# A change to a kernel

A Trainium2 kernel in raw Bass. Each change is traced through the code before it is run; then its result is given, and at the end why.

## The inputs

From the reference program:

~~~python
kernel_name = 'mk_gnn_resnorm_d1_gnn_r32_cd2db8'
_drawn_inputs = setup_inputs
def setup_inputs(seed: int=0):
    np.random.seed(seed)
    _w = jnp.asarray
    def _rec_inputs():
        import jax
        import jax.numpy as jnp
        _gk = jax.random.key(seed)
        x = -6.415e-05 + 1 * jax.random.normal(jax.random.fold_in(_gk, 1), (10000, 512), jnp.float32)
        src = jax.random.randint(jax.random.fold_in(_gk, 2), (5000,), 0, 10000, jnp.int32)
        dst = jnp.minimum((10000 * jax.random.uniform(jax.random.fold_in(_gk, 3), (5000,)) ** 2.0).astype(jnp.int32), 9999)
        _o = jnp.argsort(dst, stable=True)
        src = src[_o]
        dst = dst[_o]
        return (x, src, dst)
    x, src, dst = _rec_inputs()
    def _L0_gnn_setup():
        import jax, jax.numpy as jnp
        import numpy as np
        N, E, DM, H, DFF = (625, 20000, 512, 8, 64)
        DK = DM // H
        def _layernorm(x, g, b, eps=1e-05):
            mu = jnp.mean(x, axis=-1, keepdims=True)
            var = jnp.mean(jnp.square(x - mu), axis=-1, keepdims=True)
            return (x - mu) * jax.lax.rsqrt(var + eps) * g + b
        key = jax.random.key(seed)
        ks = jax.random.split(key, 12)
        s = 0.02
        h = jax.random.normal(ks[0], (N, DM), dtype=jnp.float32)
        src = jax.random.randint(ks[1], (E,), 0, N, dtype=jnp.int32)
        dst = jnp.sort(jax.random.randint(ks[2], (E,), 0, N, dtype=jnp.int32))
        return {'h': h, 'src': src, 'dst': dst, 'Wq': jax.random.normal(ks[3], (DM, DM), dtype=jnp.float32) * s, 'Wk': jax.random.normal(ks[4], (DM, DM), dtype=jnp.float32) * s, 'Wv': jax.random.normal(ks[5], (DM, DM), dtype=jnp.float32) * s, 'Wo': jax.random.normal(ks[6], (DM, DM), dtype=jnp.float32) * s, 'ln1_g': jnp.ones((DM,), jnp.float32), 'ln1_b': jnp.zeros((DM,), jnp.float32), 'ln2_g': jnp.ones((DM,), jnp.float32), 'ln2_b': jnp.zeros((DM,), jnp.float32), 'W1': jax.random.normal(ks[7], (DM, DFF), dtype=jnp.float32) * s, 'b1': jnp.zeros((DFF,), jnp.float32), 'W2': jax.random.normal(ks[8], (DFF, DM), dtype=jnp.float32) * s, 'b2': jnp.zeros((DM,), jnp.float32)}
    _L0_gnn_all = _L0_gnn_setup()
    _L0_gnn_in = {k: v for k, v in _L0_gnn_all.items() if k in ('Wq', 'Wk', 'Wv', 'Wo', 'ln1_g', 'ln1_b', 'ln2_g', 'ln2_b', 'W1', 'b1', 'W2', 'b2')}
    del _L0_gnn_all
    return {'x': x, 'src': src, 'dst': dst, 'L0_gnn_Wq': _L0_gnn_in['Wq'], 'L0_gnn_Wk': _L0_gnn_in['Wk'], 'L0_gnn_Wv': _L0_gnn_in['Wv'], 'L0_gnn_Wo': _L0_gnn_in['Wo'], 'L0_gnn_ln1_g': _L0_gnn_in['ln1_g'], 'L0_gnn_ln1_b': _L0_gnn_in['ln1_b'], 'L0_gnn_ln2_g': _L0_gnn_in['ln2_g'], 'L0_gnn_ln2_b': _L0_gnn_in['ln2_b'], 'L0_gnn_W1': _L0_gnn_in['W1'], 'L0_gnn_b1': _L0_gnn_in['b1'], 'L0_gnn_W2': _L0_gnn_in['W2'], 'L0_gnn_b2': _L0_gnn_in['b2']}
def setup_inputs(seed=0):
    import zlib
    import numpy as np
    out = dict(_drawn_inputs(seed))
    spreads = {'L0_gnn_ln1_g': (1.0, 0.2),
     'L0_gnn_ln1_b': (0.0, 0.1),
     'L0_gnn_ln2_g': (1.0, 0.2),
     'L0_gnn_ln2_b': (0.0, 0.1),
     'L0_gnn_b1': (0.0, 0.8),
     'L0_gnn_b2': (0.0, 0.1)}
    factors = {'L0_gnn_Wq': 8.0, 'L0_gnn_Wk': 8.0}
    for name, (base, spread) in spreads.items():
        noise = np.random.default_rng([zlib.crc32(name.encode()), seed]).standard_normal(out[name].shape)
        drawn = base * np.exp(spread * noise) if base else spread * noise
        out[name] = jnp.asarray(drawn.astype(out[name].dtype))
    for name, factor in factors.items():
        out[name] = (out[name] * factor).astype(out[name].dtype)
    return out
~~~

## The kernel

This version passes the check below. Parts that the changes do not touch are left out, as marked.

~~~python
from contextlib import ExitStack
import concourse.bass as bass
from concourse import mybir
F32 = mybir.dt.float32
F32R = mybir.dt.float32r
BF16 = mybir.dt.bfloat16
I32 = mybir.dt.int32
U32 = mybir.dt.uint32
ALU = mybir.AluOpType
ACT = mybir.ActivationFunctionType
HEADS = 8
EPS = 1e-5
# ... lines 13 to 35 left out
SLOTS = ["A", "B", "C", "D", "E0", "E1"]
JOBS = len(SLOTS)
FILLS = 4 + 4 + 2 * JOBS
def graph_attention(nc, x, src, dst, Wq, Wk, Wv, Wo, g1, be1, g2, be2, W1, b1, W2, b2, out):
    N, D = x.shape
    E = src.shape[0]
    DFF = W1.shape[1]
    P = 128
    KC = D // P
    HD = P // HEADS
    DK = D // HEADS
    ET = 125
    EG = KC * ET
    ROUNDS = E // EG
    NB = 2 * P
    TAIL = (N - (4 * ROUNDS - 1) * NB) // 2
    CT = E // ET
    CN = 8 * ROUNDS
    assert E == ROUNDS * EG and N <= 4 * ROUNDS * NB and TAIL > 0 and D == 512 and 2 * DFF == P
    ctx = ExitStack()
    with ctx:
        def sb(name, shape, dt=F32):
            return ctx.enter_context(nc.sbuf_tensor(name, shape, dt))
        def sem(name):
            return ctx.enter_context(nc.semaphore(name))
        ident = sb("ident", [P, P])
# ... lines 62 to 65 left out
        wo = [sb(f"wo_{n}", [P, KC, D], F32R) for n in ("hi", "lo")]
# ... lines 67 to 69 left out
        g2_all = sb("g2_all", [P, D])
# ... lines 71 to 74 left out
        eps_col = sb("eps_col", [P, 1])
        src_idx = sb("src_idx", [ET, CT], I32)
        dst_idx = sb("dst_idx", [ET, CT], I32)
        last_idx = sb("last_idx", [ET, CT], I32)
        node_idx = sb("node_idx", [P, CN], I32)
        src_now = sb("src_now", [ET, 4], I32)
        dst_now = sb("dst_now", [ET, 4], I32)
        last_now = sb("last_now", [ET, 4], I32)
        node_now = sb("node_now", [P, 8], I32)
        xs = sb("xs", [ET, 4, D])
        xd = sb("xd", [ET, 4, D])
        xT = [sb(f"xT_{n}", [P, KC, EG], F32R) for n in ("hi", "lo")]
        q = sb("q", [P, KC, D])
        qk = sb("qk", [P, EG])
        qk_m = sb("qk_m", [P, EG])
# ... lines 90 to 93 left out
        zs = sb("zs", [P, EG + 1])
        ex = sb("ex", [P, 2, EG])
        rz = sb("rz", [ET, 4, HEADS])
        rz_all = q[0:ET, 0, :].rearrange("p (t n) -> p t n", t=4)
        wgt = sb("wgt", [P, 2, EG])
        att = sb("att", [P, 2, EG])
        carry = sb("carry", [P, KC])
        aT = [sb(f"aT_{n}", [P, KC, EG], F32R) for n in ("hi", "lo")]
        xin = [sb(f"xin{n}", [P, 2, D]) for n in range(2)]
        xb = [sb(f"xb{n}", [P, 2, D]) for n in range(2)]
# ... lines 104 to 124 stand in the diff
        be1_row = xb[1][DFF:DFF + 1, 0, :]
        idx_raw = ex[:, :, :].rearrange("p a b -> p (a b)")[:, 0:3 * ET].bitcast(I32).rearrange("p (a b) -> p a b", a=3)
        idx_f = ex[:, :, :].rearrange("p a b -> p (a b)")[:, 512:512 + 3 * ET].rearrange("p (a b) -> p a b", a=3)
        OHT = 10
        oh_p = att[:, :, :].rearrange("p a b -> p (a b)").bitcast(BF16)[0:ET, 0:OHT * P].rearrange("p (t n) -> p t n", t=OHT)
        oh_c = wgt[:, :, :].rearrange("p a b -> p (a b)").bitcast(BF16)[0:ET, 0:OHT * CN].rearrange("p (t n) -> p t n", t=OHT)
        iota_n = qk[:, 0:P]
        iota_i = qk_m[:, 0:P].bitcast(I32)
# ... lines 133 to 144 left out
        src_picked dst_picked last_picked node_picked xs_loaded xd_loaded xin_loaded0 xin_loaded1
        mask_eq mask_done
        tr_filled xT_hi xT_lo nT_done pj_filled q_saved qk_part qk_acc qk_done score_done max_done max_carried
        decay_half decay_done weight_exp exp_done z_done z_carried zT_done rz_done rz_spread rzb_done beta_done alpha_done
# ... lines 149 to 155 stand in the diff
        for step in pe_steps:
            if step[:2] == "TX" or step.endswith(".T"):
                FILL[step] = fills
# ... lines 159 to 164 stand in the diff
            def one_round(i):
                for step in order:
# ... lines 167 to 171 left out
            if late:
                one_round(0)
                first = 1
# ... lines 175 to 184 left out
        def _(sp):
            def gate(name, value):
                sp.wait_ge(s[name], value)
                sp.sem_inc(s["gate_sp"], 1)
# ... lines 189 to 193 left out
            sp.dma_start(idx_raw[0:CT, 0, :], src.rearrange("(t e) -> t e", e=ET)).then_inc(s["idx_loaded"], 16)
            sp.dma_start(idx_raw[0:CT, 1, :], dst.rearrange("(t e) -> t e", e=ET)).then_inc(s["idx_loaded"], 16)
# ... lines 196 to 209 left out
            sp.dma_start(dst_row[:, 1:EG + 1], bcast_rows(dst, EG)).then_inc(s["row_loaded"], 16)
            sp.dma_start(w_stage["k"], Wk.rearrange("(k p) n -> p k n", p=P)).then_inc(s["wk_loaded"], 16)
            for tile, vec in ((g1_all, g1), (be2_all, be2), (g2_all, g2)):
                sp.dma_start(tile[:, :], bcast_rows(vec, D)).then_inc(s["all_loaded"], 16)
            wo_rows = Wo.rearrange("(h m d) n -> h d m n", h=HEADS, m=KC)
            for h in range(HEADS):
                sp.dma_start(w_stage["o"][HD * h:HD * h + HD, :, :], wo_rows[h]).then_inc(s["wo_loaded"], 16)
            sp.wait_ge(s["split_lo"], KC)
            sp.dma_start(w_stage["v"], Wv.rearrange("(k p) n -> p k n", p=P)).then_inc(s["wv_loaded"], 16)
            sp.wait_ge(s["b1_folded"], 1)
            sp.wait_ge(s["w1_done"], KC)
            for n in range(2):
# ... lines 222 to 228 stand in the diff
                load(1, 4 * i + 3, TAIL if last else P)
                if last:
# ... lines 231 to 235 left out
            with sp.Fori(0, ROUNDS - 1) as i:
# ... lines 237 to 239 left out
        def _(pool):
            def gate(name, value):
                pool.wait_ge(s[name], value)
                pool.sem_inc(s["gate_pool"], 1)
            pool.memset(idx_raw[0:64, 2, :], -1).then_inc(s["zero_set"], 1)
            pool.memset(dst_row[:, 0:1], -1).then_inc(s["zero_set"], 1)
            pool.memset(ident[:, :], 0.0).then_inc(s["ident_set"], 1)
# ... lines 247 to 252 left out
            pool.affine_select(out=heads, in_=heads, compare_op=ALU.is_ge, fill=0.0, base=0,
                               pattern=[[-HD, HEADS], [0, HD]], channel_multiplier=1).then_inc(s["head_set"], 1)
            pool.wait_ge(s["head_set"], 2)
            pool.affine_select(out=heads, in_=heads, compare_op=ALU.is_ge, fill=0.0, base=HD - 1,
                               pattern=[[HD, HEADS], [0, HD]], channel_multiplier=-1).then_inc(s["head_done"], 1)
            pool.iota(iota_i, pattern=[[1, P]], base=0, channel_multiplier=0).then_inc(s["iota_set"], 1)
            pool.iota(node_i.rearrange("p (b t) -> p b t", t=2), pattern=[[NB, CN // 2], [1, 2]], base=0,
                      channel_multiplier=2).then_inc(s["iota_set"], 1)
            pool.memset(eps_col[:, :], EPS).then_inc(s["init_done"], 1)
            pool.memset(mx[:, 0:1], 0.0).then_inc(s["init_done"], 1)
            pool.memset(zs[:, 0:1], 0.0).then_inc(s["init_done"], 1)
            pool.memset(carry[:, :], 0.0).then_inc(s["init_done"], 1)
            def pick(now, table, name, i, width, free=None):
                if free:
                    gate(*free)
                pool.tensor_copy(now[:, :], table[:, bass.ds(width * i, width)]).then_inc(s[name], 1)
            def gather(dest, index, name):
                pool.indirect_dma_start(dest, None, x, bass.IndirectOffsetOnAxis(ap=index.bitcast(U32), axis=0),
                                        bounds_check=N - 1, oob_is_err=False).then_inc(s[name], 16)
            def scatter(rows_ap, index, name):
                pool.indirect_dma_start(out, bass.IndirectOffsetOnAxis(ap=index.bitcast(U32), axis=0), rows_ap, None,
                                        bounds_check=N - 1, oob_is_err=False).then_inc(s[name], 16)
            def gather_group(which, i, first):
                now, table, rows_in, end = {"dst": (dst_now, dst_idx, xd, END["TXD3"]), "src": (src_now, src_idx, xs, END["TXS3"])}[which]
                loaded = "xd_loaded" if which == "dst" else "xs_loaded"
                pick(now, table, f"{which}_picked", i, 4, None if first else (loaded, 64 * i))
                gate(f"{which}_picked", i + 1)
                if not first:
                    gate("tr_filled", FILLS * (i - 1) + end)
                    if which == "dst":
                        gate("hx_done", 4 * i)
                        gate("xb_done", JOBS * i)
                for t in range(4):
                    gather(rows_in[:, t, :], now[:, t:t + 1], loaded)
            pool.wait_ge(s["idx_done"], 3)
            gather_group("dst", 0, first=True)
            gather_group("src", 0, first=True)
            def one_step(i, step):
                last = isinstance(i, int) and i == ROUNDS - 1
                if True:
                    def masks():
                        gate("mask_eq", i + 1)
                        gate("decay_done", i)
                        pool.tensor_scalar(far[:, :], nsame[:, :], FAR, -FAR, ALU.mult, ALU.add).then_inc(s["mask_done"], 1)
                        gate("mask_done", 2 * i + 1)
# ... lines 298 to 304 stand in the diff
                    elif step[0] == "K" and step != "K0":
                        m = int(step[1])
                        gate("qk_part", 4 * i + m + 1)
                        if m > 1:
                            gate("qk_acc", 3 * i + m - 1)
                        pool.tensor_tensor(qk[:, :], qk[:, :], qk_m[:, :], ALU.add).then_inc(s["qk_acc"], 1)
                    elif step == "S":
# ... lines 312 to 314 left out
                        pool.tensor_tensor(ex[:, 0, :], mx[:, 0:EG], far[:, :], ALU.add).then_inc(s["decay_half"], 1)
                        gate("decay_half", i + 1)
                        pool.tensor_tensor(ex[:, 0, :], ex[:, 0, :], mx[:, 1:EG + 1], ALU.subtract).then_inc(s["decay_done"], 1)
                        gate("decay_done", i + 1)
                        gate("weight_exp", i + 1)
                        pool.tensor_copy(mx[:, 0:1], mx[:, EG:EG + 1]).then_inc(s["max_carried"], 1)
# ... lines 321 to 324 left out
                    slot, what = step.split(".")
                    n = SLOTS.index(slot)
                    j = JOBS * i + n
                    edge = slot[0] == "E"
                    R = ET if edge else P
                    if what == "xb":
                        if not edge:
                            gate(f"xin_loaded{n % 2}", 16 * (2 * i + n // 2 + 1))
                        source = xd[:, 2 * n - 8:2 * n - 6, :] if edge else xin[n % 2]
                        gate("y_done", j)
                        pool.tensor_tensor(xb[n % 2][0:R, :, :], source[0:R, :, :],
# ... lines 336 to 361 stand in the diff
                act.wait_ge(s[name], value)
                act.sem_inc(s["gate_act"], 1)
            def by_head(ap, k):
                return ap[:, k, :].rearrange("p (h m d) -> p m h d", h=HEADS, m=KC)
            def split_hi(w, stage, loaded, permute):
                act.wait_ge(s[loaded], 16 if loaded != "wo_loaded" else 16 * HEADS)
                for k in range(KC):
                    dest = w[0][:, k, :]
# ... lines 370 to 372 left out
                    else:
                        act.activation(dest, stage[:, k, :], ACT.Copy).then_inc(s["split_hi"], 1)
# ... lines 375 to 380 left out
            def one_step(i, step):
                if True:
                    if step[:2] == "TX":
# ... lines 384 to 388 left out
                        act.activation(xT[0][:, int(step[3]), :], pT[FILL[step] % 2][:, 0:EG], ACT.Copy).then_inc(s["xT_hi"], 1)
                    elif step[0] == "Q":
# ... lines 391 to 397 stand in the diff
                        gate("weight_exp", i + 1)
                        act.activation(ex[:, :, :], ex[:, :, :], ACT.Exp).then_inc(s["exp_done"], 1)
                        act.preload_act_table(ACT.Sqrt)
                    elif step[0] == "V":
# ... lines 402 to 404 left out
                        act.activation(aT[0][:, m, :], att[:, m % 2, :], ACT.Copy).then_inc(s["a_hi"], 1)
                    if "." not in step:
                        return
                    slot, what = step.split(".")
                    n = SLOTS.index(slot)
                    j = JOBS * i + n
                    edge = slot[0] == "E"
# ... lines 412 to 431 stand in the diff
                            gate("tr_filled", FILLS * i + fill + 1)
                            gate("h_filled", j + 1)
                            act.activation(nT[:, 2 * half:2 * half + 2, 0:2 * R],
                                           pT[fill % 2][:, :].rearrange("p (a n) -> p a n", a=2)[:, :, 0:2 * R], ACT.Copy)\
                                .then_inc(s["nT_done"], 1)
                    elif what == "F1":
                        gate("h_filled", j + 2)
                        gate("f_filled", 2 * j)
# ... lines 440 to 451 stand in the diff
            def gate(name, value):
                dve.wait_ge(s[name], value)
                dve.sem_inc(s["gate_dve"], 1)
            def by_head(ap, k):
# ... lines 456 to 462 stand in the diff
            dve.tensor_copy(col_f[0:ET, :], turned[:, 2, :]).then_inc(s["last_flag"], 1)
            dve.wait_ge(s["last_flag"], 1)
            dve.tensor_tensor(part_f[0:ET, :], turned[:, 1, :], col_f[0:ET, :], ALU.is_equal).then_inc(s["last_flag"], 1)
            dve.wait_ge(s["last_flag"], 2)
            dve.scalar_tensor_tensor(last_idx[:, :], part_f[0:ET, :], float(SKIP), turned[:, 1, :], ALU.mult, ALU.add)\
                .then_inc(s["idx_done"], 1)
            splits = [0]
            def split_lo(w, stage, permute):
                for k in range(KC):
                    splits[0] += 1
                    dve.wait_ge(s["split_hi"], splits[0])
                    if permute:
                        view = lambda t: t[:, k, :].rearrange("p (m h d) -> p m h d", m=KC, h=HEADS)
                        for m in range(KC):
                            ins = dve.tensor_tensor(view(w[1])[:, m], by_head(stage, k)[:, m], view(w[0])[:, m].bitcast(F32), ALU.subtract)
                    else:
                        ins = dve.tensor_tensor(w[1][:, k, :], stage[:, k, :], w[0][:, k, :].bitcast(F32), ALU.subtract)
                    ins.then_inc(s["split_lo"], 1)
            dve.wait_ge(s["w1_loaded"], 64)
            for k in range(KC):
                dve.tensor_scalar(w1[:, k, :], w1_raw[:, k, :], g1_col[:, k:k + 1], None, ALU.mult).then_inc(s["w1_done"], 1)
# ... lines 484 to 486 left out
            dve.tensor_tensor(w2[DFF:DFF + 1, :], w2[DFF:DFF + 1, :], be1_row, ALU.add).then_inc(s["w2_done"], 1)
            dve.wait_ge(s["b1_folded"], 1)
            dve.tensor_tensor(b1_col[:, :], pF[0][0:DFF, 0:1], b1_col[:, :], ALU.add).then_inc(s["b1_done"], 1)
# ... lines 490 to 498 left out
            dve.tensor_tensor(col_f[0:ET, :], col_i[0:ET, :], low_i[0:ET, :], ALU.add).then_inc(s["digit_done"], 1)
            dve.wait_ge(s["digit_done"], 2)
            dve.wait_ge(s["iota_cast"], 1)
            for c in range(CT // OHT):
                if c:
                    dve.wait_ge(s["counted"], c)
                for oh, digit, width in ((oh_p, part_f, P), (oh_c, col_f, CN)):
                    dve.tensor_tensor(oh, iota_n[0:ET, 0:width].rearrange("p (a n) -> p a n", a=1).broadcast_to([ET, OHT, width]),
                                      digit[0:ET, OHT * c:OHT * c + OHT].rearrange("p (t a) -> p t a", a=1).broadcast_to([ET, OHT, width]),
                                      ALU.is_equal).then_inc(s["onehot"], 1)
            dve.wait_ge(s["counted"], CT // OHT)
            dve.tensor_scalar(has_edge, pS[:, 0:CN], 0.5, float(SKIP), ALU.is_gt, ALU.mult).then_inc(s["flag_done"], 1)
            dve.wait_ge(s["flag_done"], 1)
# ... lines 512 to 519 stand in the diff
                        gate("row_loaded", 16 * (i + 1))
                        gate("alpha_done", i)
                        dve.tensor_tensor(nsame[:, :], dst_row[:, 1:EG + 1], dst_row[:, 0:EG], ALU.is_equal).then_inc(s["mask_eq"], 1)
                    elif step[:2] == "TX":
                        k, fill = int(step[3]), FILL[step]
                        if step[:3] == "TXD":
                            gate("xT_hi", 2 * KC * i + k + 1)
# ... lines 527 to 530 left out
                        dve.tensor_tensor(xT[1][:, k, :], pT[fill % 2][:, 0:EG], xT[0][:, k, :].bitcast(F32), ALU.subtract)\
                            .then_inc(s["xT_lo"], 1)
                    elif step[0] == "K":
                        m = int(step[1])
                        gate("pj_filled", 16 * i + 4 + m + 1)
                        gate("q_saved", 4 * i + m + 1)
                        if m == 0:
# ... lines 538 to 544 stand in the diff
                        gate("mask_done", 2 * i + 2)
                        gate("max_carried", i)
                        dve.tensor_tensor_scan(mx[:, 1:EG + 1], far[:, :], pS[:, 0:EG], mx[:, 0:1], ALU.add, ALU.max)\
# ... lines 548 to 551 left out
                        dve.tensor_tensor(ex[:, 1, :], pS[:, 0:EG], mx[:, 1:EG + 1], ALU.subtract).then_inc(s["weight_exp"], 1)
# ... lines 553 to 555 left out
                        dve.tensor_tensor_scan(zs[:, 1:EG + 1], ex[:, 0, :], ex[:, 1, :], zs[:, 0:1], ALU.mult, ALU.add)\
                            .then_inc(s["z_done"], 1)
                        gate("z_done", i + 1)
# ... lines 559 to 565 stand in the diff
                        dve.tensor_copy(rz_all[:, :, :].rearrange("p t (h d) -> p (t h) d", h=HEADS),
                                        rz[:, :, :].rearrange("p t (h a) -> p (t h) a", a=1).broadcast_to([ET, 4 * HEADS, HD]))\
                            .then_inc(s["rz_spread"], 1)
                    elif step == "RZ":
                        gate("rzb_done", i + 1)
                        dve.tensor_tensor(ex[:, 1, :], pS[:, 0:EG], ex[:, 1, :], ALU.mult).then_inc(s["beta_done"], 1)
                        gate("beta_done", i + 1)
# ... lines 573 to 579 stand in the diff
                    n = SLOTS.index(slot)
                    j = JOBS * i + n
# ... lines 582 to 591 stand in the diff
                            gate("xr_done", j)
# ... lines 593 to 611 stand in the diff
                            gate("h_filled", j)
# ... lines 613 to 619 stand in the diff
                        gate("xr_done", j + 2)
                        gate("nm2_done", j)
                        for t in range(2):
                            gate("f_filled", 2 * j + t + 1)
# ... lines 624 to 637 stand in the diff
                        gate("t_done", j + 2)
                        inverse(2)
# ... lines 640 to 662 stand in the diff
                gate("carried", 4 * i)
                dve.tensor_tensor_scan(att[:, m % 2, :], ex[:, 0, :], wgt[:, m % 2, :], carry[:, m:m + 1], ALU.mult, ALU.add)\
                    .then_inc(s["scanned"], 1)
                gate("scanned", 4 * i + m + 1)
                dve.tensor_copy(carry[:, m:m + 1], att[:, m % 2, EG - 1:EG]).then_inc(s["carried"], 1)
                gate("a_hi", 4 * i + m + 1)
                gate("pj_filled", 16 * i)
                dve.tensor_tensor(aT[1][:, m, :], att[:, m % 2, :], aT[0][:, m, :].bitcast(F32), ALU.subtract)\
                    .then_inc(s["a_lo"], 1)
            run(dve, ORDER["dve"], one_step)
        @block.tensor
# ... lines 674 to 680 stand in the diff
            pe.wait_ge(s["w1_loaded"], 64)
            for k in range(KC):
                ins = pe.matmul(pF[0][0:DFF, 0:1], w1_raw[:, k, :], be1_col[:, k:k + 1], start=(k == 0), stop=(k == KC - 1))
            ins.then_inc(s["b1_folded"], 1)
            for c in range(CT // OHT):
                pe.wait_ge(s["onehot"], 2 * c + 2)
                for t in range(OHT):
                    ins = pe.matmul(pS[:, 0:CN], oh_p[:, t, :], oh_c[:, t, :], start=(c + t == 0), stop=(c == CT // OHT - 1 and t == OHT - 1))
                ins.then_inc(s["counted"], 1)
# ... lines 690 to 692 left out
            pe.wait_ge(s["w1_done"], KC)
            pe.wait_ge(s["w2_done"], 1)
            pe.wait_ge(s["node_done"], 1)
            pe.wait_ge(s["split_lo"], 4 * KC)
            def split_product(acc, left, right, n):
                for k in range(n):
                    for a, b in ((0, 0), (0, 1), (1, 0)):
                        ins = pe.matmul(acc, left(a, k), right(b, k), start=(k == 0 and a == b), stop=(k == n - 1 and a == 1))
                return ins
            def one_step(i, step):
                def bank_free(fill):
                    kind, count = READER[fill]
                    pe.wait_ge(s[kind], (2 * KC if kind == "xT_lo" else 2 * JOBS) * i + count)
                if True:
                    if step[:2] == "TX":
# ... lines 708 to 712 left out
                        for t in range(4):
                            ins = pe.transpose(pT[fill % 2][:, ET * t:ET * t + ET], rows_in[:, t, P * k:P * k + P], ident[0:ET, 0:ET])
                        ins.then_inc(s["tr_filled"], 1)
                    elif "." not in step and step[0] in "QKV":
                        m = int(step[1])
# ... lines 718 to 724 stand in the diff
                        pe.wait_ge(s["beta_done"], i)
# ... lines 726 to 737 stand in the diff
                    elif "." not in step and step[0] == "O":
# ... lines 739 to 745 stand in the diff
                    slot, what = step.split(".")
                    n = SLOTS.index(slot)
                    j = JOBS * i + n
# ... lines 749 to 755 stand in the diff
                            for c in range(2):
                                k = 2 * half + c
                                for t in range(2):
                                    ins = pe.transpose(pT[fill % 2][:, NB * c + R * t:NB * c + R * t + R], n1[n % 2][0:R, t, P * k:P * k + P], ident[0:R, 0:R])
                            ins.then_inc(s["tr_filled"], 1)
                    elif what == "F1":
                        pe.wait_ge(s["nT_done"], 2 * j + 2)
                        pe.wait_ge(s["x2_done"], 2 * j)
                        for k in range(KC):
                            ins = pe.matmul(pF[0][0:DFF, 0:2 * R], w1[:, k, :], nT[:, k, 0:2 * R], start=(k == 0), stop=(k == KC - 1))
                        ins.then_inc(s["h_filled"], 1)
                    elif what == "F2":
                        pe.wait_ge(s["h_done"], j + 1)
                        for t in range(2):
                            pe.matmul(pF[(t + 1) % 2][0:R, :], hT[:, R * t:R * t + R], w2[:, :], start=True, stop=True)\
                                .then_inc(s["f_filled"], 1)
            kinds, counts = [], {"xT_lo": 0, "nT_done": 0}
            for step in pe_steps:
                for _ in range(END[step] - FILL[step] if step in FILL else 0):
                    kinds.append("xT_lo" if step[0] == "T" else "nT_done")
            assert kinds[-2:] == ["nT_done"] * 2
            READER = [("nT_done", 0)] * 2
# ... lines 778 to 794 stand in the diff
        "L0_gnn_ln2_g", "L0_gnn_ln2_b", "L0_gnn_W1", "L0_gnn_b1", "L0_gnn_W2", "L0_gnn_b2"]
# ... lines 796 to 810 left out
~~~

## The check

Each version is built for the chip and then run in the instruction-level simulator with its race detector on. The run must end, and the outputs must be finite and agree with the reference within bounds. A version can fail by a data race, a semaphore race, a deadlock, NaN or inf, wrong values, a read of memory that it has not written, or a refusal by the build. The simulator fills memory that was never written with NaN and refuses most reads of bytes that still belong to an earlier tile.

## Change 1, to the kernel above

~~~diff
--- before.py
+++ after.py
@@ -104,21 +104,20 @@
         rows = sb("rows", [P, 12, D])
         n1 = [rows[:, 2 * n:2 * n + 2, :] for n in (0, 2)]
         x2 = [rows[:, 2 * n:2 * n + 2, :] for n in (1, 3)]
-        y, z = (rows[:, 2 * n:2 * n + 2, :] for n in (4, 5))
-        squares = sb("squares", [P, 2, D], BF16)
+        y = [rows[:, 2 * n:2 * n + 2, :] for n in (4, 5)]
+        squares = [None] + [sb(f"squares{n}", [P, 2, D], BF16) for n in (2, 3)]
         nT = sb("nT", [P, KC, NB])
         hT = sb("hT", [DFF + 1, NB])
         st = sb("st", [P, 2, 6])
-        mv = sb("mv", [P, 2, 2])
+        mv = [sb(f"mv{n}", [P, 2, 2]) for n in range(2)]
         sums = [None] + [sb(f"sums{n}", [P, 2]) for n in (2, 3)]
-        nmean = [None] + [sb(f"nmean{n}", [P, 2]) for n in (2, 3)]
         sq = [None] + [sb(f"sq{n}", [P, 2]) for n in (2, 3)]
-        sd = [sb(f"sd{n}", [P, 2]) for n in (1, 2, 3)]
-        rs = [sb(f"rs{n}", [P, 2]) for n in (1, 2, 3)]
+        nmean = [None] + [[sb(f"nmean{c}_{n}", [P, 2]) for n in range(2)] for c in (2, 3)]
+        sd = [[sb(f"sd{c}_{n}", [P, 2]) for n in range(2)] for c in (1, 2, 3)]
+        rs = [[sb(f"rs{c}_{n}", [P, 2]) for n in range(2)] for c in (1, 2, 3)]
         pT = [ctx.enter_context(nc.psum_tensor(f"pT{n}", [P, 512], F32)) for n in range(2)]
-        pP = [ctx.enter_context(nc.psum_tensor(f"pP{n}", [P, 512], F32)) for n in range(2)]
+        pP = [ctx.enter_context(nc.psum_tensor(f"pP{n}", [P, 512], F32)) for n in range(3)]
         pS = ctx.enter_context(nc.psum_tensor("pS", [P, 512], F32))
-        pZ = ctx.enter_context(nc.psum_tensor("pZ", [P, 512], F32))
         pF = [ctx.enter_context(nc.psum_tensor(f"pF{n}", [P, 512], F32)) for n in range(2)]
         w_stage = {"q": q[:, :, :], "k": rows[:, 0:4, :], "o": rows[:, 4:8, :], "v": q[:, :, :]}
         w1_raw = xin[0][:, 0, 0:KC * DFF].rearrange("p (k f) -> p k f", k=KC)
@@ -149,7 +148,7 @@
         weighted scanned carried a_hi a_lo
         hx_done st1_done mv1_done sd1_done rs1_done n1_done xb_done xr_done
         h_filled h_done f_filled x2_done nm2_done sq2_done sd2_done rs2_done t_done
-        y_done nm3_done sq3_done sd3_done rs3_done z_rows out_node out_edge""".split()
+        y_done nm3_done sq3_done sd3_done rs3_done z_rows out_node out_edge0 out_edge1""".split()
         s = {name: sem(name) for name in names}
         FILL, END, fills = {}, {}, 0
         pe_steps = [step for step in ORDER["pe"] if not step.endswith("-")] + [step[:-1] for step in ORDER["pe"] if step.endswith("-")]
@@ -159,6 +158,9 @@
                 fills += 2 if step.endswith(".T") else 1
                 END[step] = fills
         PLACE = {f"{kind}{m}": 4 * n + m for n, kind in enumerate("QKVO") for m in range(4)}
+        BANK = [n % 3 for n in range(15)] + [1]
+        def bank(step):
+            return pP[BANK[PLACE[step]]]
         def run(engine, order, one_step, keep_last=False):
             late = [step for step in order if step.endswith("-")]
             first, end = 0, ROUNDS - (1 if keep_last else 0)
@@ -222,7 +224,7 @@
                 sp.dma_start(xin[n][:, :, :], rows_of(n)).then_inc(s[f"xin_loaded{n}"], 16)
             def round_loads(i, last):
                 def load(n, block_no, parts=P):
-                    gate("n1_done", JOBS * i + n + 1)
+                    gate("n1_done", JOBS * i + n + 2)
                     gate("xb_done", JOBS * i + n + 1)
                     sp.dma_start(xin[n % 2][0:parts, :, :], rows_of(block_no, parts)).then_inc(s[f"xin_loaded{n % 2}"], 16)
                 load(0, 4 * i + 2)
@@ -298,7 +300,7 @@
                         pool.tensor_scalar(nsame[:, :], nsame[:, :], -1.0, 0.0, ALU.mult, ALU.add).then_inc(s["mask_done"], 1)
                     if step == "TXD":
                         masks()
-                        pick(last_now, last_idx, "last_picked", i, 4, ("out_edge", 64 * i))
+                        pick(last_now, last_idx, "last_picked", i, 4, ("out_edge1", 32 * i))
                         if isinstance(i, int) and i == 0:
                             pool.wait_ge(s["node_done"], 1)
                         pick(node_now, node_idx, "node_picked", i, 8, ("out_node", 128 * i))
@@ -336,26 +338,27 @@
                                            be2_all[0:R, :].rearrange("p (a d) -> p a d", a=1).broadcast_to([R, 2, D]), ALU.add)\
                             .then_inc(s["xb_done"], 1)
                     elif what == "xr":
-                        gate("n1_done", j + 1)
+                        gate("n1_done", j + 2)
                         gate("t_done", j)
                         gate("sq2_done", j)
                         pool.tensor_tensor(x2[n % 2][0:R, :, :], n1[n % 2][0:R, :, :],
                                            g1_all[0:R, :].rearrange("p (a d) -> p a d", a=1).broadcast_to([R, 2, D]), ALU.mult)\
                             .then_inc(s["xr_done"], 1)
                     elif what == "out":
-                        gate("z_rows", j + 1)
+                        gate("z_rows", j + 2)
                         gate("last_picked" if edge else "node_picked", i + 1)
                         for t in range(2):
                             if edge:
-                                scatter(z[0:R, t, :], last_now[:, 2 * (n - 4) + t:2 * (n - 4) + t + 1], "out_edge")
+                                scatter(y[n % 2][0:R, t, :], last_now[:, 2 * (n - 4) + t:2 * (n - 4) + t + 1], f"out_edge{n - 4}")
                             else:
-                                scatter(z[0:R, t, :], node_now[:, 2 * n + t:2 * n + t + 1], "out_node")
+                                scatter(y[n % 2][0:R, t, :], node_now[:, 2 * n + t:2 * n + t + 1], "out_node")
             pool.wait_ge(s["all_loaded"], 48)
             pool.wait_ge(s["node_done"], 1)
             pool.sem_inc(s["xr_done"], 1)
             run(pool, ORDER["pool"], one_step, keep_last=True)
             pool.wait_ge(s["out_node"], 128 * ROUNDS)
-            pool.wait_ge(s["out_edge"], 64 * ROUNDS)
+            pool.wait_ge(s["out_edge0"], 32 * ROUNDS)
+            pool.wait_ge(s["out_edge1"], 32 * ROUNDS)
         @block.scalar
         def _(act):
             def gate(name, value):
@@ -391,7 +394,7 @@
                         m = int(step[1])
                         gate("pj_filled", 16 * i + m + 1)
                         gate("rzb_done", i)
-                        act.activation(q[:, m, 0:EG], pP[m % 2][:, 0:EG], ACT.Copy).then_inc(s["q_saved"], 1)
+                        act.activation(q[:, m, 0:EG], bank(step)[:, 0:EG], ACT.Copy).then_inc(s["q_saved"], 1)
                     elif step == "S":
                         act.preload_act_table(ACT.Exp)
                         gate("decay_done", i + 1)
@@ -412,20 +415,20 @@
                     R = ET if edge else P
                     def deviation(c, var, scale):
                         gate(f"rs{c}_done", j)
-                        act.activation(sd[c - 1][0:R, :], var, ACT.Sqrt, bias=eps_col[0:R, :], scale=scale)\
+                        act.activation(sd[c - 1][n % 2][0:R, :], var, ACT.Sqrt, bias=eps_col[0:R, :], scale=scale)\
                             .then_inc(s[f"sd{c}_done"], 1)
-                    def squares_of(c, source, dest):
+                    def squares_of(c, source):
                         gate(f"nm{c}_done", j + 1)
-                        gate(f"sd{c}_done", j)
-                        for t in range(2):
-                            ins = act.activation(dest[0:R, t, :], source[0:R, t, :], ACT.Square,
-                                                 bias=nmean[c - 1][0:R, t:t + 1], accum_out=sq[c - 1][0:R, t:t + 1])
+                        gate(f"sd{c}_done", j + 1)
+                        for t in range(2):
+                            ins = act.activation(squares[c - 1][0:R, t, :], source[0:R, t, :], ACT.Square,
+                                                 bias=nmean[c - 1][n % 2][0:R, t:t + 1], accum_out=sq[c - 1][0:R, t:t + 1])
                         ins.then_inc(s[f"sq{c}_done"], 1)
                         gate(f"sq{c}_done", j + 1 + (c == 2))
                         deviation(c, sq[c - 1][0:R, :], 1.0 / D)
                     if what == "sd":
                         gate("mv1_done", 2 * j + 2)
-                        deviation(1, mv[0:R, :, 1], 1.0)
+                        deviation(1, mv[n % 2][0:R, :, 1], 1.0)
                     elif what == "T":
                         for half in range(2):
                             fill = FILL[step] + half
@@ -440,12 +443,13 @@
                         act.activation(hT[0:DFF, 0:2 * R], pF[0][0:DFF, 0:2 * R], ACT.Relu, bias=b1_col[:, :]).then_inc(s["h_done"], 1)
                     elif what == "sq":
                         gate("sq2_done", j + 1)
-                        squares_of(2, x2[n % 2], squares)
+                        squares_of(2, x2[n % 2])
                     elif what == "sq3":
-                        gate("out_edge", 64 * i + 32 * max(n - 4, 0))
-                        gate("out_node", 128 * i + 32 * min(n, 4))
-                        squares_of(3, y, z)
+                        gate("sq3_done", j)
+                        squares_of(3, y[n % 2])
             act.sem_inc(s["sq2_done"], 1)
+            for c in (1, 2, 3):
+                act.sem_inc(s[f"sd{c}_done"], 1)
             run(act, ORDER["act"], one_step)
         @block.vector
         def _(dve):
@@ -456,7 +460,7 @@
                 return ap[:, k, :].rearrange("p (h m d) -> p m h d", h=HEADS, m=KC)
             dve.wait_ge(s["idx_loaded"], 64)
             dve.tensor_copy(idx_f[0:CT, :, :], idx_raw[0:CT, :, :]).then_inc(s["idx_cast"], 1)
-            turned = pZ[0:ET, 0:3 * CT].rearrange("p (a t) -> p a t", a=3)
+            turned = pF[1][0:ET, 0:3 * CT].rearrange("p (a t) -> p a t", a=3)
             dve.wait_ge(s["idx_turned"], 1)
             dve.tensor_copy(src_idx[:, :], turned[:, 0, :]).then_inc(s["idx_done"], 1)
             dve.tensor_copy(dst_idx[:, :], turned[:, 1, :]).then_inc(s["idx_done"], 1)
@@ -512,8 +516,8 @@
             dve.tensor_tensor(node_idx[:, :], has_edge, node_i, ALU.add).then_inc(s["node_done"], 1)
             split_lo(wv, w_stage["v"], True)
             split_lo(wo, w_stage["o"], False)
-            dve.sem_inc(s["t_done"], 1)
-            dve.sem_inc(s["y_done"], 1)
+            for name in ("n1_done", "t_done", "y_done", "z_rows", "rs1_done", "rs2_done", "rs3_done"):
+                dve.sem_inc(s[name], 1)
             def one_step(i, step):
                 if True:
                     if step == "TXD":
@@ -538,7 +542,7 @@
                             gate("score_done", i)
                         else:
                             gate("qk_acc", 3 * i + m - 1)
-                        dve.tensor_tensor((qk if m == 0 else qk_m)[:, :], pP[m % 2][:, 0:EG], q[:, m, 0:EG], ALU.mult)\
+                        dve.tensor_tensor((qk if m == 0 else qk_m)[:, :], bank(step)[:, 0:EG], q[:, m, 0:EG], ALU.mult)\
                             .then_inc(s["qk_part"], 1)
                     elif step == "S":
                         gate("score_done", i + 1)
@@ -559,7 +563,7 @@
                         dve.tensor_copy(zs[:, 0:1], zs[:, EG:EG + 1]).then_inc(s["z_carried"], 1)
                     elif step == "ZT":
                         gate("zT_done", i + 1)
-                        dve.reciprocal(rz[:, :, :], pZ[0:ET, :].rearrange("p (t h d) -> p t h d", t=4, h=HEADS)[:, :, :, 0])\
+                        dve.reciprocal(rz[:, :, :], pS[0:ET, :].rearrange("p (t h d) -> p t h d", t=4, h=HEADS)[:, :, :, 0])\
                             .then_inc(s["rz_done"], 1)
                         gate("rz_done", i + 1)
                         gate("rzb_done", i)
@@ -573,7 +577,7 @@
                         dve.scalar_tensor_tensor(ex[:, 0, :], ex[:, 1, :], 1.0, nsame[:, :], ALU.subtract, ALU.mult)\
                             .then_inc(s["alpha_done"], 1)
                     elif step[0] == "V":
-                        weigh(i, int(step[1]), int(step[1]) % 2)
+                        weigh(i, int(step[1]), bank(step))
                     if "." not in step:
                         return
                     slot, what = step.split(".")
@@ -582,10 +586,10 @@
                     edge = slot[0] == "E"
                     R = ET if edge else P
                     def inverse(c):
-                        gate(f"sd{c}_done", j + 1)
-                        gate({1: "n1_done", 2: "y_done", 3: "z_rows"}[c], j + (c == 2))
-                        dve.reciprocal(rs[c - 1][0:R, :], sd[c - 1][0:R, :]).then_inc(s[f"rs{c}_done"], 1)
-                        gate(f"rs{c}_done", j + 1)
+                        gate(f"sd{c}_done", j + 2)
+                        gate({1: "n1_done", 2: "y_done", 3: "z_rows"}[c], j)
+                        dve.reciprocal(rs[c - 1][n % 2][0:R, :], sd[c - 1][n % 2][0:R, :]).then_inc(s[f"rs{c}_done"], 1)
+                        gate(f"rs{c}_done", j + 2)
                     if what == "sum1":
                         if edge:
                             gate("tr_filled", FILLS * i + END["C.T" if n == 4 else "D.T"])
@@ -593,19 +597,20 @@
                             for t in range(2):
                                 o = 2 * (n - 4) + t
                                 gate("pj_filled", 16 * i + 12 + o + 1)
-                                dve.tensor_tensor(n1[n % 2][0:R, t, :], pP[o % 2][0:R, :], xd[:, o, :], ALU.add)\
+                                dve.tensor_tensor(n1[n % 2][0:R, t, :], bank(f"O{o}")[0:R, :], xd[:, o, :], ALU.add)\
                                     .then_inc(s["hx_done"], 1)
                             gate("hx_done", 4 * i + 2 * (n - 4) + 2)
                         else:
                             gate(f"xin_loaded{n % 2}", 16 * (2 * i + n // 2 + 1))
                         source = n1[n % 2] if edge else xin[n % 2]
+                        gate("mv1_done", 2 * j)
                         for t in range(2):
                             dve.bn_stats(st[0:R, t, :], source[0:R, t, :]).then_inc(s["st1_done"], 1)
                         gate("n1_done", j)
                         gate("sd1_done", j)
                         for t in range(2):
                             gate("st1_done", 2 * j + t + 1)
-                            dve.bn_aggr(mv[0:R, t, :], st[0:R, t, :]).then_inc(s["mv1_done"], 1)
+                            dve.bn_aggr(mv[n % 2][0:R, t, :], st[0:R, t, :]).then_inc(s["mv1_done"], 1)
                     elif what == "norm1":
                         inverse(1)
                         if not edge:
@@ -613,7 +618,7 @@
                             gate("xr_done", j)
                         source = n1[n % 2] if edge else xin[n % 2]
                         for t in range(2):
-                            ins = dve.tensor_scalar(n1[n % 2][0:R, t, :], source[0:R, t, :], mv[0:R, t, 0:1], rs[0][0:R, t:t + 1],
+                            ins = dve.tensor_scalar(n1[n % 2][0:R, t, :], source[0:R, t, :], mv[n % 2][0:R, t, 0:1], rs[0][n % 2][0:R, t:t + 1],
                                                     ALU.subtract, ALU.mult)
                         ins.then_inc(s["n1_done"], 1)
                     elif what == "x2":
@@ -624,14 +629,14 @@
                             dve.scalar_tensor_tensor(x2[n % 2][0:R, t, :], pF[(t + 1) % 2][0:R, :], 1.0, x2[n % 2][0:R, t, :],
                                                      ALU.mult, ALU.add, accum_out=sums[1][0:R, t:t + 1]).then_inc(s["x2_done"], 1)
                         gate("x2_done", 2 * j + 2)
-                        gate("t_done", j + 1)
-                        gate("sq2_done", j + 1)
-                        dve.tensor_scalar(nmean[1][0:R, :], sums[1][0:R, :], -1.0 / D, None, ALU.mult).then_inc(s["nm2_done"], 1)
+                        gate("t_done", j)
+                        gate("sq2_done", j)
+                        dve.tensor_scalar(nmean[1][n % 2][0:R, :], sums[1][0:R, :], -1.0 / D, None, ALU.mult).then_inc(s["nm2_done"], 1)
                     elif what == "t":
                         gate("nm2_done", j + 1)
-                        gate("z_rows", j)
-                        for t in range(2):
-                            ins = dve.scalar_tensor_tensor(y[0:R, t, :], x2[n % 2][0:R, t, :], nmean[1][0:R, t:t + 1], g2_all[0:R, :],
+                        gate(*{0: ("out_edge0", 32 * i), 1: ("out_edge1", 32 * i)}.get(n, ("out_node", 128 * i + 32 * (n - 1))))
+                        for t in range(2):
+                            ins = dve.scalar_tensor_tensor(y[n % 2][0:R, t, :], x2[n % 2][0:R, t, :], nmean[1][n % 2][0:R, t:t + 1], g2_all[0:R, :],
                                                            ALU.add, ALU.mult)
                         ins.then_inc(s["t_done"], 1)
                     elif what == "norm2":
@@ -640,23 +645,23 @@
                         gate("xb_done", j + 1)
                         gate("nm3_done", j)
                         for t in range(2):
-                            ins = dve.scalar_tensor_tensor(y[0:R, t, :], y[0:R, t, :], rs[1][0:R, t:t + 1], xb[n % 2][0:R, t, :],
+                            ins = dve.scalar_tensor_tensor(y[n % 2][0:R, t, :], y[n % 2][0:R, t, :], rs[1][n % 2][0:R, t:t + 1], xb[n % 2][0:R, t, :],
                                                            ALU.mult, ALU.add, accum_out=sums[2][0:R, t:t + 1])
                         ins.then_inc(s["y_done"], 1)
                         gate("y_done", j + 2)
                         gate("z_rows", j)
-                        dve.tensor_scalar(nmean[2][0:R, :], sums[2][0:R, :], -1.0 / D, None, ALU.mult).then_inc(s["nm3_done"], 1)
+                        dve.tensor_scalar(nmean[2][n % 2][0:R, :], sums[2][0:R, :], -1.0 / D, None, ALU.mult).then_inc(s["nm3_done"], 1)
                     elif what == "norm3":
                         inverse(3)
                         for t in range(2):
-                            ins = dve.tensor_scalar(z[0:R, t, :], y[0:R, t, :], nmean[2][0:R, t:t + 1], rs[2][0:R, t:t + 1],
+                            ins = dve.tensor_scalar(y[n % 2][0:R, t, :], y[n % 2][0:R, t, :], nmean[2][n % 2][0:R, t:t + 1], rs[2][n % 2][0:R, t:t + 1],
                                                     ALU.add, ALU.mult)
                         ins.then_inc(s["z_rows"], 1)
-            def weigh(i, m, bank):
+            def weigh(i, m, v):
                 gate("pj_filled", 16 * i + 8 + m + 1)
                 gate("beta_done", i + 1)
                 gate("scanned", 4 * i + max(m - 1, 0))
-                dve.tensor_tensor(wgt[:, m % 2, :], pP[bank][:, 0:EG], ex[:, 1, :], ALU.mult).then_inc(s["weighted"], 1)
+                dve.tensor_tensor(wgt[:, m % 2, :], v[:, 0:EG], ex[:, 1, :], ALU.mult).then_inc(s["weighted"], 1)
                 gate("weighted", 4 * i + m + 1)
                 gate("alpha_done", i + 1)
                 gate("a_lo", 4 * i + max(m - 1, 0))
@@ -674,7 +679,7 @@
         def _(pe):
             pe.wait_ge(s["ident_done"], 1)
             pe.wait_ge(s["idx_cast"], 1)
-            turned = pZ[0:ET, 0:3 * CT].rearrange("p (a t) -> p a t", a=3)
+            turned = pF[1][0:ET, 0:3 * CT].rearrange("p (a t) -> p a t", a=3)
             for a in range(3):
                 ins = pe.transpose(turned[:, a, :], idx_f[0:CT, a, :], ident[0:CT, 0:CT])
             ins.then_inc(s["idx_turned"], 1)
@@ -718,7 +723,7 @@
                         w = {"Q": wq, "K": wk, "V": wv}[step[0]]
                         pe.wait_ge(s["xT_lo"], 2 * KC * i + (KC if step[0] == "Q" else 2 * KC))
                         free_bank(i, PLACE[step])
-                        split_product(pP[PLACE[step] % 2][:, 0:EG], lambda a, k: w[a][:, k, P * m:P * m + P], lambda b, k: xT[b][:, k, :], KC)\
+                        split_product(bank(step)[:, 0:EG], lambda a, k: w[a][:, k, P * m:P * m + P], lambda b, k: xT[b][:, k, :], KC)\
                             .then_inc(s["pj_filled"], 1)
                     elif step == "S":
                         pe.wait_ge(s["qk_acc"], 3 * i + 3)
@@ -726,12 +731,12 @@
                         pe.matmul(pS[:, 0:EG], same_head[:, :], qk[:, :], start=True, stop=True).then_inc(s["score_done"], 1)
                     elif step == "ZT":
                         pe.wait_ge(s["z_done"], i + 1)
+                        pe.wait_ge(s["weight_exp"], i + 1)
                         for t in range(4):
-                            ins = pe.transpose(pZ[0:ET, P * t:P * t + P], zs[:, 1 + ET * t:1 + ET * t + ET], ident[:, :])
+                            ins = pe.transpose(pS[0:ET, P * t:P * t + P], zs[:, 1 + ET * t:1 + ET * t + ET], ident[:, :])
                         ins.then_inc(s["zT_done"], 1)
                     elif step == "RZ":
                         pe.wait_ge(s["rz_spread"], i + 1)
-                        pe.wait_ge(s["weight_exp"], i + 1)
                         for t in range(4):
                             ins = pe.transpose(pS[:, ET * t:ET * t + ET], rz_all[:, t, :], ident[0:ET, 0:ET])
                         ins.then_inc(s["rzb_done"], 1)
@@ -739,7 +744,7 @@
                         t = int(step[1])
                         pe.wait_ge(s["a_lo"], 4 * i + 4)
                         free_bank(i, PLACE[step])
-                        split_product(pP[PLACE[step] % 2][0:ET, :], lambda a, m: aT[a][:, m, ET * t:ET * t + ET], lambda b, m: wo[b][:, m, :], KC)\
+                        split_product(bank(step)[0:ET, :], lambda a, m: aT[a][:, m, ET * t:ET * t + ET], lambda b, m: wo[b][:, m, :], KC)\
                             .then_inc(s["pj_filled"], 1)
                     if "." not in step:
                         return
@@ -749,7 +754,7 @@
                     edge = slot[0] == "E"
                     R = ET if edge else P
                     if what == "T":
-                        pe.wait_ge(s["n1_done"], j + 1)
+                        pe.wait_ge(s["n1_done"], j + 2)
                         for half in range(2):
                             fill = FILL[step] + half
                             bank_free(fill)
@@ -778,17 +783,13 @@
             for kind in kinds[:-2]:
                 counts[kind] += 1
                 READER.append((kind, counts[kind]))
-            def free_bank(i, used):
-                if used < 2:
+            def free_bank(i, place):
+                before = [n for n in range(place) if BANK[n] == BANK[place]]
+                if before:
+                    kind, m = divmod(before[-1], 4)
+                    pe.wait_ge(s[("q_saved", "qk_part", "weighted", "hx_done")[kind]], 4 * i + m + 1)
+                else:
                     pe.wait_ge(s["hx_done"], 4 * i)
-                elif used < 6:
-                    pe.wait_ge(s["q_saved"], 4 * i + used - 1)
-                elif used < 10:
-                    pe.wait_ge(s["qk_part"], 4 * i + used - 5)
-                elif used < 14:
-                    pe.wait_ge(s["weighted"], 4 * i + used - 9)
-                else:
-                    pe.wait_ge(s["hx_done"], 4 * i + used - 13)
             pe.sem_inc(s["h_filled"], 1)
             run(pe, ORDER["pe"], one_step)
 _INS = ["x", "src", "dst", "L0_gnn_Wq", "L0_gnn_Wk", "L0_gnn_Wv", "L0_gnn_Wo", "L0_gnn_ln1_g", "L0_gnn_ln1_b",
~~~

### Trace

1. Hunks in order.
- Buffers: y becomes two pairs, rows 8:10 and 10:12; z goes. `squares` becomes two BF16 tiles, indices 1 and 2. `mv`, `nmean`, `sd`, `rs` gain a parity index. pP grows to three banks and pZ goes.
- Semaphores: `out_edge` splits in two.
- `BANK` and `bank(step)` replace parity.
- Load, Pool and PE gates on `n1_done` gain one.
- Pool: `pick` of last_now gates on `out_edge1`; scatters read y.
- Act: `squares_of` writes squares; `sd{c}_done` gets +1 each.
- DVE: seven semaphores get +1; `turned` moves to pF[1]; ZT reads pS; `inverse`, `sum1`, x2, t, norm2 and norm3 are re-gated.
- PE: ZT writes pS, and `free_bank` is rewritten.

2. Space. PSUM: pT 2, pP 3, pS 1, pF 2 make 8 banks, as 2+2+1+1+2 did. SBUF: one more BF16 [P,2,512] tile is 2048 bytes per partition, and the small tiles add tens of bytes. The remaining total cannot be formed from the printed lines; growth is near 2.3 KiB.

3. Projection banks. `[n % 3 for n in range(15)] + [1]` gives Q 0,1,2,0; K 1,2,0,1; V 2,0,1,2; O 0,1,2,1. Place 15 (O3) shares bank 1 with place 13 (O1), so `before[-1]` is 13: kind 3, m 1, wait `hx_done` 4i+2. O2, place 14 in bank 2, waits for place 11: `weighted` 4i+4. Places 0, 1, 2 wait for `hx_done` 4i, covering all four readers of the previous round. K0 (place 4) waits for place 1, `q_saved` 4i+2. V0 (8) waits for 5, `qk_part` 4i+2. O0 (12) waits for 9, `weighted` 4i+2. Could O3 then deadlock? O1 is consumed by sum1 of E0, which waits `pj_filled` 16i+14 and so does not need O2 or O3. PE would block in O3 on that reader if E0's other needs come later in PE: `tr_filled` at END["C.T"], where C.T precedes or follows O3. ORDER is left out, so its position cannot be checked; before the change O3 waited for `hx_done` 4i+2 too (15-13=2). The same wait closes it. Q2 formerly waited on `q_saved`; it now waits on `hx_done`, already met by Q0.

4. pF[1] as `turned`. PE writes it after idx_cast; DVE reads it until `idx_done`. Who writes pF[1] next? Only F2 with t=0, `pF[(t + 1) % 2]`. That follows `h_done`, itself behind the setup wait `node_done`, incremented later than the turned reads on the in-order DVE. The last reading of `turned` finishes earlier: last_idx waits on last_flag, and its own `idx_done` stands before node_done in the queue. Does completion follow? `last_idx` is read-complete before Pool's `idx_done` 3 gathers, and those feed every round. F2 is ordered through the loops. Another user, `b1_folded`, is in pF[0], another bank. Counting uses pS. This holds.

5. pS in ZT. Readers of pS scores: the max scan and the `weight_exp` subtract. PE waits `weight_exp` i+1 before the ZT transposes; the subtract is after the scan in the DVE queue, and its mx input needs the scan done. RZ writes pS after `rz_spread` i+1, which follows `rz_done` i+1, the reader of ZT. Next round's S has a left-out line beside `beta_done` i, which is the RZ reader: `pe.wait_ge(s["beta_done"], i)`. The bank is guarded. DVE's reciprocal reads only column d=0 of each head, as before: t 4 × 128, fully written by four transposes of width 128.

6. Pre-increments on DVE: n1, t, y, z_rows, rs1..3 start at 1; formerly only t and y. Act: sq2, sd1..3 start at 1. The meaning of `gate("rs{c}_done", j)` in `deviation` is then that job j-2 has completed its reciprocal (count through job m is m+2). sd[c-1][n%2] was read by job j-2's reciprocal: 1+(j-1)=j. Right. In `inverse`, `sd` j+2 means job j done: right. `gate({1: n1, 2: y, 3: z_rows}, j)` means job j-2's readers of rs done: right for parity. `rs` j+2 is job j: right.

7. JOBS is 6, so parity of n equals parity of j.  sum1: `mv1_done` 2j means both aggregations of job j-1 have finished reading st, which is single. `n1_done` j: norm1 of j-2 read mv[n%2]. `sd1_done` j: sd of j-2 read mv[n%2]. For job 0 all pass. Job 1: `n1_done` 1 is the pre-increment. Good. For edges, n1 is overwritten by hx at lines partly left out before `hx_done`: the guards there show `tr_filled` at C.T or D.T, meaning PE read n1 of job j-2. Does Pool's xr read of n1 j-2 also close? A line 592 or 595 is left out; the printed non-edge line is `gate("xr_done", j)`, and xr starts at 1, so j means j-2. Unchanged meaning.

8. `n1_done` consumers. load(n) waits JOBS*i+n+2 : job n done. Pool xr and PE T wait j+2. Are there unprinted users of `n1_done`, `z_rows`, `rs` or `sd`? Left-out regions include Pool 321–324, Act 384–388, DVE 548–551 and 553–555, and PE 708–712, belonging to non-slot steps. Sum1's `gate("n1_done", j)` formerly meant j-1; now j-2, matching mv.

9. norm1 for jobs writes n1[n%2] and reads st-derived `mv`; `sd1` fed it. Fine. Act: `squares_of` for c=2: `gate("sd2_done", j+1)` means sd of j-1 done, which read sq[1], single. `gate("sq2_done", j+1)` in the step means squares of j-1 completed, so the squares[1] tile is free; `sq2` starts at 1. Then `sq2_done` j+2 (c==2 adds 1): job j. For c=3: sq3 starts at 0, `gate sq3_done j` means j-1 done, then j+1. Right. sq3 reads y[n%2] after `nm3_done` j+1; nm3 starts at 0. Right.

10. nmean[1][n%2] at x2: readers are t of j-2 and sq of j-2: `t_done` j and `sq2_done` j, both with base 1: job j-2. Right. sums[1] single: the accumulating x2 of job j gates `nm2_done` j, i.e. j-1. x2 buffer: xr gates `t_done` j and `sq2_done` j, unchanged.

11. t step writes y[n%2]. Previous readers: norm2 and norm3 of j-2 in place, sq3 of j-2, and the scatter of j-2. The out gates by n: n=0 needs E0 of round i-1 (`out_edge0` 32*i, two scatters of 16 per round); n=1 needs E1: `out_edge1` 32*i. n=2: `out_node` 128i+32*1; n=3: +64; n=4: +96; n=5: +128. Job j-2 for n=4 is n=2, the third: 96. Right. Scatter waits `z_rows` j+2, so norm3 is done, and norm3's sq3 ordering holds through sd3. Does a shared `out_node` count mix scatters?

12. That is a question for out_node: before, z was single, and `sq3` gated on `out_node` 128i+32*min(n,4), so every earlier job's scatters had completed before the next job's were issued. Now with y[0] and y[1], A's and B's scatters, 32 each, may be in flight together. C's t waits `out_node` ≥ 128i+32, which A's 32 meet, or 16 from A and 16 from B, or partial increments of several. Job B's scatter is issued after `z_rows` for B, and B's norm3 does not wait on A's scatter: of the scatter counts, B's t wrote y[1] gated only on `out_edge1`. Hence, when C's t waits, B's scatters may be pending, and different increments can satisfy the threshold. The author split out_edge into two for exactly this, but out_node remains single.

13. Is the wait closed by something ordering B's issue after C's t wait? Scatter B is on Pool after `z_rows` j+2; DVE's norm3 of B precedes or follows C's t by the unseen ORDER. If DVE runs C.t before B.norm3, B's scatter cannot be issued before C's t gate passes, and the wait for 32 can be met only by A. Likewise D.t at 64 before C.norm3, E0.t at 96 before D.norm3, and E1.t at 128 after all nodes: exact.  With the two-job pipelining, t of job n+1 ahead of norm3 of n is plausible: norm2 is between t and norm3. The gate for y[n%2] parity suggests t of j+2 against norm3 of j+1: the pipeline would have to run one job ahead.

14. Constraint: C.t after A.norm3 is needed and B.norm3 before C.t is optional. x2 gates on `t_done` j only. PE T and F1 for C precede C.t. The split of out_edge fits an order where t of A in the next round (needs E0) may precede or follow E1's scatter; a single `out_edge` would have been met by mixed increments if E1's came first. So for A.t the author needed the split, whereas out_node with thresholds could mix likewise. ORDER in lines 13 to 35 is left out and unchanged by the diff; it was tuned for z single, in which sq3 of B waited A's scatter.

15. In the old order norm3(A) then B: y was single, and t of B waited `z_rows` j, so B.t came after A.norm3. Therefore the unchanged DVE order has norm3(n) before t(n+1), and so B.norm3 stands before C.t on DVE. When C.t waits, z_rows for B has been or can be reached, so B's scatter may be issued with A's unfinished. Unless Pool gates order them: the `out` step waits only `z_rows` and `node_picked`.

16. Other items: `pick` of last_now gates on `out_edge1` 32i only, while E0 scatters also read last_now. E0 of round i-1 is issued earlier on Pool, but the pick has no wait on `out_edge0`, and whether `out_edge1` covers E0's index read is open: a possible data race. DVE's t on A gates `out_edge0` 32i, but Pool's pick at TXD does not observe it unless something it waited on follows A.t of round i, which comes later. node_picked uses all 128i. E0's scatter precedes E1's by a whole job in time.

17. Weighing. An ordering hole and a doubt remain. `out_node` 128i+32 for C can be met by increments from A's or B's scatters, both open at once: any checker of semaphore waits meets this in round 0, on every schedule given step 15's derived order. The `last_now` pick after `out_edge1` alone is met only in round 1. The first is a wait on a count that different DMAs can supply; its consequence would also be a y write under a pending read. The forecast is a semaphore race, with a data race as the runner-up; a pass would need Pool's queue order to count as completion order.

Verdict before the run: it fails with a semaphore race (chance of passing: 30 in 100).

### Result

The version failed with a semaphore race.

~~~text
SemaphoreRace: DVE (I-2292) waits for semaphore $201 out_node >= 32, which can be met by Pool (I-282) (incremented it to 16), Pool (I-285) (incremented it to 32) and also by Pool (I-353) (incremented it to 48), Pool (I-356) (incremented it to 64): on hardware the wait may pass after either.
~~~

## Trying a fix

Step 12 found it: C.t wants A's scatters, I-282 and I-285, yet B's, I-353 and I-356, fill the same `out_node`. A count per parity closes this. Step 16's doubt is removed too: the `last_now` pick also waits for `out_edge0`.

~~~diff
--- before.py
+++ after.py
@@ -149,5 +149,5 @@
         hx_done st1_done mv1_done sd1_done rs1_done n1_done xb_done xr_done
         h_filled h_done f_filled x2_done nm2_done sq2_done sd2_done rs2_done t_done
-        y_done nm3_done sq3_done sd3_done rs3_done z_rows out_node out_edge0 out_edge1""".split()
+        y_done nm3_done sq3_done sd3_done rs3_done z_rows out_node0 out_node1 out_edge0 out_edge1""".split()
         s = {name: sem(name) for name in names}
         FILL, END, fills = {}, {}, 0
@@ -301,8 +301,10 @@
                     if step == "TXD":
                         masks()
+                        gate("out_edge0", 32 * i)
                         pick(last_now, last_idx, "last_picked", i, 4, ("out_edge1", 32 * i))
                         if isinstance(i, int) and i == 0:
                             pool.wait_ge(s["node_done"], 1)
-                        pick(node_now, node_idx, "node_picked", i, 8, ("out_node", 128 * i))
+                        gate("out_node0", 64 * i)
+                        pick(node_now, node_idx, "node_picked", i, 8, ("out_node1", 64 * i))
                     elif step[0] == "K" and step != "K0":
                         m = int(step[1])
@@ -352,10 +354,11 @@
                                 scatter(y[n % 2][0:R, t, :], last_now[:, 2 * (n - 4) + t:2 * (n - 4) + t + 1], f"out_edge{n - 4}")
                             else:
-                                scatter(y[n % 2][0:R, t, :], node_now[:, 2 * n + t:2 * n + t + 1], "out_node")
+                                scatter(y[n % 2][0:R, t, :], node_now[:, 2 * n + t:2 * n + t + 1], f"out_node{n % 2}")
             pool.wait_ge(s["all_loaded"], 48)
             pool.wait_ge(s["node_done"], 1)
             pool.sem_inc(s["xr_done"], 1)
             run(pool, ORDER["pool"], one_step, keep_last=True)
-            pool.wait_ge(s["out_node"], 128 * ROUNDS)
+            pool.wait_ge(s["out_node0"], 64 * ROUNDS)
+            pool.wait_ge(s["out_node1"], 64 * ROUNDS)
             pool.wait_ge(s["out_edge0"], 32 * ROUNDS)
             pool.wait_ge(s["out_edge1"], 32 * ROUNDS)
@@ -635,5 +638,5 @@
                     elif what == "t":
                         gate("nm2_done", j + 1)
-                        gate(*{0: ("out_edge0", 32 * i), 1: ("out_edge1", 32 * i)}.get(n, ("out_node", 128 * i + 32 * (n - 1))))
+                        gate(*((f"out_edge{n}", 32 * i) if n < 2 else (f"out_node{n % 2}", 64 * i + 32 * (n // 2))))
                         for t in range(2):
                             ins = dve.scalar_tensor_tensor(y[n % 2][0:R, t, :], x2[n % 2][0:R, t, :], nmean[1][n % 2][0:R, t:t + 1], g2_all[0:R, :],
~~~

C and D now wait for 64i+32 and E0 and E1 for 64i+64, each on its own parity. The next scatters on that count follow the waiting t through `z_rows`, so none can stand in. Both picks wait for all readers of their tables. One more semaphore is needed. The unseen ORDER and a fault that the early stop hid are the remaining risks; a pass is likely. Chance of passing: 82 in 100.

The patched version passed the check.

The run confirms the patched version as a whole; it was not run on a chip. The patch cures the fault: each `out_node` count now has one parity's scatters, and the next on it follow the waiting `t`. A and B may still be in flight together, so nothing of the change is given up. The `last_now` wait for `out_edge0` was not tested alone. One count per slot would do as well.

## Why change 1 failed

An increment that a wait did not count and that could stand in for a counted one is safe only when it is ordered after that wait or after the increments counted. B's had neither order. Before the change `sq3` waited for `out_node` 128i+32*min(n,4) before writing the single z, so B's scatter followed A's completion.

A chip could be harmed too: the Trainium skill's page on DMA says two in-flight DMAs sharing a semaphore can satisfy a wait early (not run).

The trace in hindsight. Steps 12 and 15 decided it. Step 12 found the shared count at C's threshold of 32. Step 15 removed the doubt of step 13 by reading the DVE order off the old `z_rows` gate. Step 7 is false in one detail: lines 592 and 595 are both printed, and 592, `gate("xr_done", j)`, is the edge branch's own gate before the `n1` overwrite, while the non-edge one stands in `norm1`; its conclusion holds. Step 5 likewise speaks of a left-out line in S where none is left out: the `beta_done` wait stands directly between the `qk_acc` wait and the matmul. Steps 13, 14 and 16 lean on ORDER, which is left out; step 13's guess that `t` might run ahead of `norm3` was overtaken by step 15. Step 2's growth near 2.3 KiB does not follow from its own terms: 2048 bytes and 80 bytes of small tiles make about 2.1 KiB before any padding. Step 14 says that x2 gates on `t_done` j only, but it also waits for `sq2_done` j and `nm2_done` j; the conclusion does not turn on it. The pass settles, for the simulator, the bank doubts of steps 3 to 5, as the patch touches none of that code. The possible second fault of step 16, the `last_now` pick gated on `out_edge1` alone, was not reached by the failing run. The patched version waits for `out_edge0` there too, so no run shows whether the check would have reported it.

To carry over. When a single output buffer is doubled and the wait that serialized its DMAs goes, check every threshold on the semaphore they share: once two can be in flight, a count short of their total no longer tells which of them finished.
